# A change to a kernel

A Trainium2 kernel in raw Bass for eight cores. Each change is traced through the code before it is run; then its result is given, and at the end why.

## The inputs

From the reference program:

~~~python
kernel_name = 'mk_dlrm_tower_d1_rec_r8_9563c3'
~~~

The reference program's inputs, by name, type and shape, before any split over the cores:

~~~text
dense_ctx: float32 [2048, 16]
ids: int32 [2048, 39]
tbl_0: float32 [125000, 16]
tbl_1: float32 [125000, 16]
tbl_2: float32 [1250, 16]
tbl_3: float32 [12500, 16]
tbl_4: float32 [12500, 16]
tbl_5: float32 [12500, 16]
tbl_6: float32 [1000, 16]
tbl_7: float32 [125000, 16]
tbl_8: float32 [12500, 16]
tbl_9: float32 [125000, 16]
tbl_10: float32 [1250, 16]
tbl_11: float32 [1250, 16]
tbl_12: float32 [125000, 16]
tbl_13: float32 [1250, 16]
tbl_14: float32 [12500, 16]
tbl_15: float32 [125000, 16]
tbl_16: float32 [1000, 16]
tbl_17: float32 [125000, 16]
tbl_18: float32 [1250, 16]
tbl_19: float32 [125000, 16]
tbl_20: float32 [125000, 16]
tbl_21: float32 [1000, 16]
tbl_22: float32 [1250, 16]
tbl_23: float32 [12500, 16]
tbl_24: float32 [12500, 16]
tbl_25: float32 [1250, 16]
tbl_26: float32 [12500, 16]
tbl_27: float32 [1250, 16]
tbl_28: float32 [1250, 16]
tbl_29: float32 [1000, 16]
tbl_30: float32 [1250, 16]
tbl_31: float32 [125000, 16]
tbl_32: float32 [1250, 16]
tbl_33: float32 [12500, 16]
tbl_34: float32 [1250, 16]
tbl_35: float32 [1000, 16]
tbl_36: float32 [1250, 16]
tbl_37: float32 [1250, 16]
tbl_38: float32 [125000, 16]
W_top1: float32 [272, 512]
b_top1: float32 [512]
W_top2: float32 [512, 256]
b_top2: float32 [256]
W_top3: float32 [256, 1]
L0_rec_w0: float32 [39, 39, 128]
L0_rec_w1: float32 [39, 64, 128]
L0_rec_w2: float32 [39, 64, 128]
L0_rec_b0: float32 [128]
L0_rec_b1: float32 [128]
L0_rec_b2: float32 [128]
~~~

## The kernel

This version passes the check below.

~~~python
from collections import namedtuple
from contextlib import ExitStack
import concourse.bass as bass
from concourse import mybir
F32 = mybir.dt.float32
F32R = mybir.dt.float32r
I32 = mybir.dt.int32
ALU = mybir.AluOpType
ACT = mybir.ActivationFunctionType
AX_X = mybir.AxisListType.X
CORES = 8
P = 128
FIELDS = 39
D = 16
S = 128
HALF = S // 2
ROWS = 256
CHUNKS = 16
CHUNK_ROWS = [ROWS // CHUNKS] * CHUNKS
ROW0 = [sum(CHUNK_ROWS[:c]) for c in range(CHUNKS)]
RW = CHUNK_ROWS[0]
W = RW * D
JT = 3
T0 = 7
ROWS0 = JT * FIELDS
LAST0 = (JT - 1) * FIELDS
PARTS0 = [range(0, 4), range(4, T0)]
XROWS = 64
TK = 20
GT = 5
PARTS = TK // GT
SPLIT = [3, 2, 3, 2]
MAX_SPLIT = max(SPLIT)
SPLITS = sum(SPLIT)
WHOLES = TK - SPLITS
SPLIT_TILES = [(layer, (part + 1) * GT - SPLIT[part] + at) for layer in (1, 2) for part in range(PARTS) for at in range(SPLIT[part])]
WHOLE_TILES = [(layer, part * GT + at) for layer in (1, 2) for part in range(PARTS) for at in range(GT - SPLIT[part])]
PRODS = 5
HIGHS = 5
LOWS = 5
AHEAD = 3
FILLS = PARTS * GT // 2
SLOTS = AHEAD * PARTS
LAG = 2
STEP = P // RW
LOOKUPS = -(-FIELDS // STEP)
N_LOOKUPS = CHUNKS * LOOKUPS
LOOKUP0 = [c * LOOKUPS for c in range(CHUNKS)]
AGAIN = -(-(JT * T0 - 1) // STEP)
GATHER_FIRST = 18
GATHER_EACH = 16
WARM = 24
BRIDGE = 20
Group = namedtuple("Group", "layer chunk part")
def lookups(c):
    return [(f0, min(STEP, FIELDS - f0)) for f0 in range(0, FIELDS, STEP)]
SEL0 = STEP * LOOKUPS
SEL_W = HALF + FIELDS + SEL0
PICK_W = FIELDS + (JT - 1) * T0 + T0 - 1
PAIRED = HALF + FIELDS
SEL_PARTS = 7
def sequence():
    order = [Group(0, 0, part) for part in range(len(PARTS0))]
    for c in range(CHUNKS):
        order += [Group(1, c, part) for part in range(PARTS)]
        after = [Group(0, c + 1, part) for part in range(len(PARTS0))] if c + 1 < CHUNKS else []
        if c == 1:
            order += [Group(2, 0, part) for part in range(2)] + after + [Group(2, 0, part) for part in range(2, PARTS)]
        else:
            order += after + [Group(2, c - 1, part) for part in range(PARTS if c else 0)]
    return order + [Group(2, CHUNKS - 1, part) for part in range(PARTS)]
GROUPS = sequence()
INDEX = {g: n for n, g in enumerate(GROUPS)}
def first_of(layer, c):
    return INDEX[Group(layer, c, 0)]
def last_of(layer, c):
    return INDEX[Group(layer, c, (len(PARTS0) if layer == 0 else PARTS) - 1)]
SUBS = [n for n, g in enumerate(GROUPS) if g.layer]
SUB_OF = {n: s for s, n in enumerate(SUBS)}
def is_stacked(part):
    return part == PARTS - 1
def subs_until(n):
    return sum(m <= n for m in SUBS)
def tiles_in(g):
    return len(PARTS0[g.part]) if g.layer == 0 else GT
def split_at(layer, part):
    return (layer - 1) * SPLITS + sum(SPLIT[:part])
def whole_at(layer, part):
    return (layer - 1) * WHOLES + sum(GT - many for many in SPLIT[:part])
def build(nc, dense_t_in, ids, table, w0_fwd, w0_swp, w12, small, wt1, wt2, out):
    H1 = wt1.shape[1]
    H2 = wt2.shape[1]
    M1, M2 = H1 // P, H2 // P
    ctx = ExitStack()
    with ctx:
        def sb(name, shape, dt=F32):
            return ctx.enter_context(nc.sbuf_tensor(name, shape, dt))
        def bank(name):
            return ctx.enter_context(nc.psum_tensor(name, [P, 512], F32))
        def sem(name):
            return ctx.enter_context(nc.semaphore(name))
        x0_rows = nc.dram_tensor("x0_rows", (CHUNKS * XROWS * W,), F32, kind="Internal")
        w0_sb = sb("w0_sb", [P, T0, S])
        w_whole = sb("w_whole", [P, 2 * WHOLES, S])
        w_high = sb("w_high", [P, 2 * SPLITS, S], F32R)
        w_low = sb("w_low", [P, 2 * SPLITS, S], F32R)
        ids_sb = sb("ids_sb", [P, 2, N_LOOKUPS], I32)
        rows_sb = sb("rows_sb", [P, N_LOOKUPS], I32)
        emb = sb("emb", [P, N_LOOKUPS, D])
        pair0 = sb("pair0", [P, 2, T0, W])
        x0_three = sb("x0_three", [P, 2, W])
        xh = sb("xh", [P, SLOTS, GT, W])
        prod = sb("prod", [P, PRODS, GT, W])
        high = sb("high", [P, HIGHS, MAX_SPLIT + 1, W], F32R)
        low = sb("low", [P, LOWS, MAX_SPLIT, W], F32R)
        direct01 = sb("direct01", [P, 2, W])
        direct2 = sb("direct2", [P, 2, W])
        sum01 = sb("sum01", [P, ROWS])
        sum2 = sb("sum2", [P, ROWS])
        small_sb = sb("small_sb", [P, small.shape[1]])
        dense_t = sb("dense_t", [D, ROWS])
        top_at = (CHUNKS * PARTS) % SLOTS
        top = [xh[:, top_at + i].rearrange("p t w -> p (t w)") for i in range(3)]
        wt1_sb = top[0][:, 0:2 * H1].rearrange("p (k m) -> p k m", m=H1)
        wt1d_sb = top[1][0:D, 0:H1]
        wt2_sb = top[2][:, 0:M1 * H2].rearrange("p (k m) -> p k m", m=H2)
        ident = sb("ident", [P, P])
        sel_sb = sb("sel_sb", [P, SEL_W + PICK_W + RW])
        x0_two = sb("x0_two", [PAIRED, W], F32R)
        h1 = pair0[:, 0, 0:M1, :]
        h2 = pair0[:, 0, M1:M1 + M2, :]
        y_sb = pair0[0:1, 1, 0, :]
        own_row = sel_sb[:, SEL_W + PICK_W:]
        bias_sb = small_sb[:, 0:3]
        bt1_sb = small_sb[:, 3:3 + M1]
        bt2_sb = small_sb[:, 3 + M1:3 + M1 + M2]
        wt3_sb = small_sb[:, 3 + M1 + M2:3 + M1 + 2 * M2].unsqueeze(2)
        PIECES = 2
        stage = [xh[:, 2 * PARTS + i].rearrange("p t w -> p (t w)")[:, 0:SPLITS * S]
                 .rearrange("p (t s) -> p t s", s=S) for i in range(PIECES)]
        placed = xh[:, PARTS]
        picks = low[0:PAIRED].rearrange("p s t w -> p (s t w)")
        pick_xh, pick_pair = picks[:, 0:TK * P], picks[:, TK * P:TK * P + (T0 + 1) * ROWS0]
        w0_swapped = prod[:, PRODS - 1].rearrange("p t w -> p (t w)")[:, 0:T0 * S].rearrange("p (t s) -> p t s", s=S)
        z0, z1, x0_ps, xk1 = bank("z0"), bank("z1"), bank("x0_ps"), bank("xk1")
        late = ctx.enter_context(nc.psum_tensor("z2_xk2", [P, 4 * 512], F32))
        z2 = [late[:, i * 512:(i + 1) * 512] for i in range(2)]
        xk2 = [late[:, i * 512:(i + 1) * 512] for i in range(2, 4)]
        fill_ps = [b[:, 0:2 * W] for b in (x0_ps, z1, xk1, z2[0], z2[1], xk2[0], xk2[1])]
        FILL_BANK = [0, 1, 2, 3, 4, 5, 6, 0, 3, 4]
        FIRST_FILLS = 3
        first_pairs = late[0:ROWS0, 0:T0 * W].rearrange("p (t w) -> p t w", w=W)
        h1_ps = [b[:, 0:ROWS] for b in (z0, z1, xk1, x0_ps)]
        h2_ps = [b[:, 0:ROWS] for b in xk2]
        y_ps = z0[0:1, ROWS:2 * ROWS]
        s_ids = [sem(f"ids_loaded{i}") for i in range(2)]
        s_rows = sem("table_rows_ready")
        s_w0 = sem("w0_loaded")
        s_stage = [sem(f"w_stage_loaded{i}") for i in range(PIECES)]
        s_whole = [sem(f"w_whole_loaded{layer}") for layer in (1, 2)]
        s_ident = sem("identity_made")
        s_selzero = sem("sel_zeroed")
        s_sel = sem("sel_made")
        s_pick = sem("pair_picks_ready")
        s_pickxh = sem("xh_picks_ready")
        s_gather0 = [sem(f"looked_up0_{n}") for n in range(LOOKUPS)]
        s_placed = sem("lookups_placed")
        s_x0col = sem("x0_columns")
        s_x0high = sem("x0_high_ready")
        s_x0low = sem("x0_low_ready")
        s_spread = sem("first_pairs_spread")
        s_three0 = sem("first_x0_three_ready")
        s_fillps = sem("xh_spread")
        s_fill = sem("xh_filled")
        s_small = sem("small_loaded")
        s_w0zero = sem("w0_zeroed")
        s_w0sum = sem("w0_summed")
        s_whigh = sem("w_high_ready")
        s_wlow = sem("w_low_ready")
        s_hzero = sem("lower_halves_zeroed")
        s_gather = [sem(f"looked_up{c}") for c in range(CHUNKS)]
        s_x0 = [sem(f"x0_stored{i}") for i in range(2)]
        s_three = [sem(f"x0_three_loaded{i}") for i in range(2)]
        s_pair0 = [sem(f"pair0_loaded{i}") for i in range(2)]
        s_xh = [sem(f"xh_loaded{slot}") for slot in range(SLOTS)]
        s_x0ps = sem("x0_ps_ready")
        s_xk1 = sem("xk1_ready")
        s_xk2 = sem("xk2_ready")
        s_prod = sem("products_made")
        s_high = sem("highs_made")
        s_low = sem("lows_made")
        s_main = sem("groups_summed")
        s_lowsum = sem("lows_summed")
        s_z = [sem(f"z{layer}_read") for layer in range(3)]
        s_red01 = sem("direct01_reduced")
        s_red2 = sem("direct2_reduced")
        s_top = sem("top_weights_loaded")
        s_h1 = sem("h1_products")
        s_h1a = sem("h1_ready")
        s_h2 = sem("h2_products")
        s_h2a = sem("h2_ready")
        s_y = sem("y_products")
        s_ya = sem("y_ready")
        s_out = sem("out_stored")
        block = ctx.enter_context(nc.Block())
        def x0_at(c, field):
            return (c * XROWS + field) * W
        def xh_slot(c, part):
            return (c * PARTS + part) % SLOTS
        def halves(part):
            many = GT - is_stacked(part)
            pieces = [(0, 0, 2 * part * GT, GT), (HALF, 0, (2 * part + 1) * GT, many)]
            return pieces + [(HALF, many, 2 * part * GT + many, 1)] * (many < GT)
        def xh_loads(c, part):
            return 16 * len(halves(part)) * (c // AHEAD + (c % AHEAD > 0))
        def loads_of(c):
            return (c + 1) // 2
        def z_of(layer, c):
            return (z0, z1, z2[c % 2])[layer][:, 0:W]
        def prod_tiles(n):
            g = GROUPS[n]
            return prod[0:ROWS0 if g.layer == 0 else P, n % PRODS, 0:tiles_in(g), :]
        def prod_sub(s):
            return prod[:, SUBS[s] % PRODS, GT - SPLIT[GROUPS[SUBS[s]].part]:GT, :]
        def high_sub(s):
            part = GROUPS[SUBS[s]].part
            first = MAX_SPLIT + 1 - SPLIT[part] if is_stacked(part) else 0
            return high[:, s % HIGHS, first:first + SPLIT[part], :]
        def low_sub(s):
            return low[:, s % LOWS, 0:SPLIT[GROUPS[SUBS[s]].part], :]
        def piece(i):
            return slice(i * SPLITS, (i + 1) * SPLITS)
        @block.sync
        def _(sp):
            for i, some in enumerate((slice(0, LOOKUPS), slice(LOOKUPS, N_LOOKUPS))):
                sp.dma_start(ids_sb[:, :, some], ids[:, :, some]).then_inc(s_ids[i], 16)
            sp.dma_start(w0_sb[0:ROWS0], w0_fwd).then_inc(s_w0, 16)
            sp.dma_start(w0_swapped[0:ROWS0], w0_swp).then_inc(s_w0, 16)
            def load_weights(i):
                first, last = i * SPLITS, (i + 1) * SPLITS - 1
                sp.dma_start(stage[i][:, 0:SPLITS - 1], w12[:, first:last, :]).then_inc(s_stage[i], 16)
                for lo in (0, HALF):
                    sp.dma_start(stage[i][lo:lo + HALF, SPLITS - 1:SPLITS], w12[0:HALF, last:last + 1, :]
                                 ).then_inc(s_stage[i], 16)
                sp.dma_start(w_whole[:, i * WHOLES:(i + 1) * WHOLES, :],
                             w12[:, 2 * SPLITS + i * WHOLES:2 * SPLITS + (i + 1) * WHOLES, :]
                             ).then_inc(s_whole[i], 16)
            sp.wait_ge(s_gather0[1], 16)
            for i in range(PIECES):
                load_weights(i)
            def store_x0(c):
                sp.wait_ge(s_gather[c], 16 * LOOKUPS)
                full, used = LOOKUPS - 1, RW * lookups(c)[-1][1]
                for field, n0, n1, rows in ((0, 0, full, P), (0, full, LOOKUPS, used), (FIELDS, 0, AGAIN, P)):
                    sp.dma_start(bass.AP(x0_rows, x0_at(c, field) + n0 * P * D, [[D, rows], [P * D, n1 - n0], [1, D]]),
                                 emb[0:rows, LOOKUP0[c] + n0:LOOKUP0[c] + n1, :]).then_inc(s_x0[c % 2], 16)
            def wait_stored(c):
                sp.wait_ge(s_x0[c % 2], 16 * 3 * loads_of(c))
            def load_pair0(c):
                wait_stored(c)
                if c >= 2:
                    sp.wait_ge(s_prod, last_of(0, c - 2) + 1)
                    if c > 2:
                        sp.wait_ge(s_x0ps, c - 2)
                for j in range(JT):
                    sp.dma_start(x0_three[j * FIELDS:(j + 1) * FIELDS, c % 2, :],
                                 bass.AP(x0_rows, x0_at(c, 0), [[W, FIELDS], [1, W]])).then_inc(s_three[c % 2], 16)
                for j in range(JT):
                    sp.dma_start(pair0[j * FIELDS:(j + 1) * FIELDS, c % 2],
                                 bass.AP(x0_rows, x0_at(c, j * T0), [[W, FIELDS], [1, T0 * W]])
                                 ).then_inc(s_pair0[c % 2], 16)
            def load_xh(c, part):
                slot = xh_slot(c, part)
                for lo, t, field, many in halves(part):
                    sp.dma_start(xh[lo:lo + HALF, slot, t:t + many, :],
                                 bass.AP(x0_rows, x0_at(c, field), [[0, HALF], [1, many * W]])
                                 ).then_inc(s_xh[slot], 16)
            store_x0(1)
            for c in range(1, AHEAD):
                load_pair0(c)
                sp.wait_ge(s_x0col, 1)
                if c == AHEAD - 1:
                    sp.wait_ge(s_wlow, PIECES)
                for part in range(PARTS):
                    if part == PARTS // 2:
                        store_x0(c + 1)
                    load_xh(c, part)
            for c in range(3, CHUNKS):
                load_pair0(c)
                if c + 1 < CHUNKS:
                    store_x0(c + 1)
                for part in range(PARTS):
                    sp.wait_ge(s_prod, INDEX[Group(2, c - AHEAD, part)] + 1)
                    load_xh(c, part)
            for part in range(3):
                sp.wait_ge(s_prod, INDEX[Group(2, CHUNKS - AHEAD, part)] + 1)
                if part == 0:
                    sp.dma_start(wt1_sb, wt1[0:2 * P, :].rearrange("(k p) m -> p k m", p=P)).then_inc(s_top, 16)
                elif part == 1:
                    sp.dma_start(wt1d_sb, wt1[2 * P:2 * P + D, :]).then_inc(s_top, 16)
                else:
                    sp.dma_start(wt2_sb, wt2.rearrange("(k p) m -> p k m", p=P)).then_inc(s_top, 16)
            sp.wait_ge(s_ya, 1)
            sp.dma_start(out.rearrange("b o -> o b"), y_sb).then_inc(s_out, 16)
            sp.wait_ge(s_out, 16)
        @block.gpsimd
        def _(pool):
            def look_up(at):
                pool.indirect_dma_start(emb[:, at, :], None, table,
                                        bass.IndirectOffsetOnAxis(ap=rows_sb[:, at:at + 1], axis=0)
                                        ).then_inc(s_gather[at // LOOKUPS] if at >= LOOKUPS else s_gather0[at], 16)
            pool.memset(ident[:], 0.0).then_inc(s_ident, 1)
            pool.wait_ge(s_ident, 1)
            pool.affine_select(ident[:], ident[:], [[-1, P]], ALU.not_equal, 1.0, base=0, channel_multiplier=1
                               ).then_inc(s_ident, 1)
            for i, some in enumerate((slice(0, LOOKUPS), slice(LOOKUPS, N_LOOKUPS))):
                pool.wait_ge(s_ids[i], 16)
                pool.tensor_tensor(rows_sb[:, some], ids_sb[:, 0, some], ids_sb[:, 1, some], ALU.add).then_inc(s_rows, 1)
                pool.wait_ge(s_rows, i + 1)
                for n in range(some.start, min(some.stop, GATHER_FIRST)):
                    look_up(n)
            at = GATHER_FIRST
            for s in range(len(SUBS)):
                pool.wait_ge(s_high, s + 1)
                if s == 0:
                    pool.wait_ge(s_fillps, FILLS)
                    pool.wait_ge(s_hzero, 1)
                if s >= LOWS:
                    pool.wait_ge(s_lowsum, s - LOWS + 1)
                pool.tensor_tensor(low_sub(s), prod_sub(s), high_sub(s).bitcast(F32), ALU.subtract).then_inc(s_low, 1)
                if at < N_LOOKUPS and (s < GATHER_EACH or s % (2 * PARTS) < LOOKUPS):
                    look_up(at)
                    at += 1
        @block.scalar
        def _(act):
            act.wait_ge(s_ids[0], 16)
            act.dma_start(small_sb[:], small).then_inc(s_small, 16)
            act.dma_start(dense_t[:], dense_t_in).then_inc(s_small, 16)
            act.wait_ge(s_sel, SEL_PARTS)
            def pick_from(first, pattern):
                return bass.AP(sel_sb, SEL_W + first, [[SEL_W + PICK_W + RW, PAIRED]] + pattern)
            act.activation(pick_pair[:, 0:ROWS0].rearrange("p (j f) -> p j f", f=FIELDS),
                           pick_from(0, [[0, JT], [1, FIELDS]]), ACT.Copy).then_inc(s_pick, 1)
            act.activation(pick_pair[:, ROWS0:].rearrange("p (t j f) -> p t j f", j=JT, f=FIELDS),
                           pick_from(0, [[1, T0], [T0, JT], [1, FIELDS]]), ACT.Copy).then_inc(s_pick, 1)
            for part in range(PARTS):
                act.activation(pick_xh[:, part * GT * P:(part + 1) * GT * P]
                               .rearrange("p (t h k) -> p t h k", h=2, k=HALF),
                               pick_from(2 * part * GT, [[1, GT], [GT, 2], [0, HALF]]), ACT.Copy).then_inc(s_pickxh, 1)
            act.wait_ge(s_pickxh, PARTS)
            act.activation(pick_xh[:, (TK - 1) * P:].rearrange("p (h k) -> p h k", k=HALF),
                           pick_from(2 * (PARTS - 1) * GT + GT - 1, [[0, 2], [0, HALF]]), ACT.Copy).then_inc(s_pickxh, 1)
            def fill(i):
                act.wait_ge(s_fillps, i + 1)
                act.activation(xh[:, 0:PARTS].rearrange("p s t w -> p (s t w)")[:, 2 * i * W:2 * (i + 1) * W],
                               fill_ps[FILL_BANK[i]], ACT.Copy).then_inc(s_fill, 1)
            def split_weights(i):
                act.wait_ge(s_stage[i], 3 * 16)
                act.activation(w_high[:, piece(i), :], stage[i], ACT.Copy).then_inc(s_whigh, 1)
            act.activation(high[0:HALF, :, MAX_SPLIT, :], sel_sb[0:HALF, 0:1].unsqueeze(2).broadcast_to([HALF, HIGHS, W]),
                           ACT.Copy).then_inc(s_hzero, 1)
            act.wait_ge(s_x0col, 1)
            act.activation(x0_two[:], z1[0:PAIRED, 0:W], ACT.Copy).then_inc(s_x0high, 1)
            act.wait_ge(s_spread, 1)
            act.activation(x0_three[0:ROWS0, 0, :], x0_ps[0:ROWS0, 0:W], ACT.Copy).then_inc(s_three0, 1)
            for i in range(FIRST_FILLS):
                fill(i)
            split_weights(0)
            act.wait_ge(s_small, 2 * 16)
            def relu(dst, layer, c, lo, hi):
                return act.activation(dst, z_of(layer, c)[lo:hi], ACT.Relu, bias=bias_sb[lo:hi, layer:layer + 1])
            def copy_x0(c):
                act.wait_ge(s_three[c % 2], 16 * JT * loads_of(c))
                act.wait_ge(s_prod, last_of(0, c - 1) + 1)
                if c == 1:
                    act.wait_ge(s_fill, FILLS)
                act.activation(x0_ps[0:ROWS0, 0:W], x0_three[0:ROWS0, c % 2, :], ACT.Copy).then_inc(s_x0ps, 1)
            def activate0(c):
                act.wait_ge(s_main, last_of(0, c) + 1)
                if c == 0:
                    act.wait_ge(s_fill, FIRST_FILLS)
                else:
                    act.wait_ge(s_prod, last_of(1, c - 1) + 1)
                relu(xk1[0:HALF, 0:W], 0, c, 0, HALF)
                relu(xk1[HALF:S, 0:W], 0, c, 0, HALF).then_inc(s_xk1, 1)
                if c >= 2:
                    act.wait_ge(s_red01, c - 1)
                relu(direct01[0:HALF, c % 2, :], 0, c, HALF, S).then_inc(s_z[0], 1)
            def activate1(c):
                act.wait_ge(s_lowsum, subs_until(last_of(1, c)))
                if c >= 2:
                    act.wait_ge(s_prod, last_of(2, c - 2) + 1)
                relu(xk2[c % 2][0:HALF, 0:W], 1, c, 0, HALF)
                relu(xk2[c % 2][HALF:S, 0:W], 1, c, 0, HALF).then_inc(s_xk2, 1)
                relu(direct01[HALF:S, c % 2, :], 1, c, HALF, S).then_inc(s_z[1], 1)
            def activate2(c):
                act.wait_ge(s_lowsum, subs_until(last_of(2, c)))
                if c >= 2:
                    act.wait_ge(s_red2, c - 1)
                relu(direct2[:, c % 2, :], 2, c, 0, S).then_inc(s_z[2], 1)
            for n, g in enumerate(GROUPS):
                if g.layer:
                    s = SUB_OF[n]
                    act.wait_ge(s_prod, n + 1)
                    if s >= HIGHS:
                        act.wait_ge(s_main, SUBS[s - HIGHS] + 1)
                        act.wait_ge(s_low, s - HIGHS + 1)
                    both = SPLIT[g.part] - is_stacked(g.part)
                    if is_stacked(g.part):
                        act.activation(high_sub(s)[HALF:P, both, :], prod_sub(s)[HALF:P, both, :], ACT.Copy)
                    act.activation(high_sub(s)[:, 0:both, :], prod_sub(s)[:, 0:both, :], ACT.Copy).then_inc(s_high, 1)
                for c in range(CHUNKS):
                    if c and n == first_of(0, c) - (3 if c > 1 else 1):
                        copy_x0(c)
                    if n == min(last_of(0, c) + LAG, first_of(1, c) - 1):
                        activate0(c)
                        if c == 0:
                            for i in range(FIRST_FILLS, FILLS):
                                fill(i)
                    if c == 0 and n == last_of(1, 0):
                        split_weights(1)
                    if n == min(last_of(1, c) + LAG + 2, first_of(2, c) - 1):
                        activate1(c)
                    if n == min(last_of(2, c) + LAG + 2, len(GROUPS) - 1):
                        activate2(c)
            for m in range(M1):
                act.wait_ge(s_h1, m + 1)
                act.activation(h1[:, m, :], h1_ps[m], ACT.Relu, bias=bt1_sb[:, m:m + 1]).then_inc(s_h1a, 1)
            for m in range(M2):
                act.wait_ge(s_h2, m + 1)
                act.activation(h2[:, m, :], h2_ps[m], ACT.Relu, bias=bt2_sb[:, m:m + 1]).then_inc(s_h2a, 1)
            act.wait_ge(s_y, 1)
            act.activation(y_sb, y_ps, ACT.Copy).then_inc(s_ya, 1)
        @block.vector
        def _(dve):
            def place(n):
                rows = P if n < LOOKUPS - 1 else RW * lookups(0)[-1][1]
                dve.wait_ge(s_gather0[n], 16)
                dve.tensor_tensor(placed[0:rows, n, :].rearrange("p (b d) -> p b d", d=D),
                                  emb[0:rows, n, :].unsqueeze(1).broadcast_to([rows, RW, D]),
                                  own_row[0:rows].unsqueeze(2).broadcast_to([rows, RW, D]), ALU.mult
                                  ).then_inc(s_placed, 1)
            def low_weights(i):
                dve.wait_ge(s_whigh, i + 1)
                dve.tensor_tensor(w_low[:, piece(i), :], stage[i], w_high[:, piece(i), :].bitcast(F32),
                                  ALU.subtract).then_inc(s_wlow, 1)
            dve.memset(sel_sb[:], 0.0).then_inc(s_selzero, 1)
            dve.wait_ge(s_selzero, 1)
            dve.wait_ge(s_ident, 2)
            for dst, groups in ((own_row, "p (g b) -> p b g"), (sel_sb[:, SEL0:SEL0 + STEP], "p (g b) -> p g b"),
                                (sel_sb[:, SEL0 + HALF:SEL0 + HALF + STEP], "p (g b) -> p g b")):
                dve.tensor_reduce(dst, ident[:].rearrange(groups, b=RW), AX_X, ALU.add).then_inc(s_sel, 1)
            for lo, hi in ((0, HALF), (HALF, PAIRED)):
                for at in range(0, PICK_W, FIELDS):
                    many = min(FIELDS, PICK_W - at)
                    dve.tensor_copy(sel_sb[lo:hi, SEL_W + at:SEL_W + at + many], ident[lo:hi, lo:lo + many]
                                    ).then_inc(s_sel, 1)
            dve.wait_ge(s_sel, SEL_PARTS)
            for n in range(LOOKUPS):
                place(n)
            dve.wait_ge(s_x0high, 1)
            dve.tensor_tensor(x0_two[HALF:PAIRED], z1[HALF:PAIRED, 0:W], x0_two[HALF:PAIRED].bitcast(F32),
                              ALU.subtract).then_inc(s_x0low, 1)
            dve.wait_ge(s_w0, 32)
            dve.memset(w0_swapped[0:FIELDS, 0, :], 0.0).then_inc(s_w0zero, 1)
            dve.wait_ge(s_w0zero, 1)
            dve.tensor_tensor(w0_sb[0:ROWS0], w0_sb[0:ROWS0], w0_swapped[0:ROWS0], ALU.add).then_inc(s_w0sum, 1)
            dve.wait_ge(s_w0sum, 1)
            def multiply(n):
                g = GROUPS[n]
                many = tiles_in(g)
                if g.layer == 0 and g.chunk == 0:
                    dve.wait_ge(s_spread, 2 + g.part)
                    dve.wait_ge(s_three0, 1)
                    tiles = PARTS0[g.part]
                    rows, one = ROWS0, first_pairs[:, tiles[0]:tiles[0] + many, :]
                    other = x0_three[0:ROWS0, 0, :]
                elif g.layer == 0:
                    dve.wait_ge(s_pair0[g.chunk % 2], 16 * JT * loads_of(g.chunk))
                    dve.wait_ge(s_x0ps, g.chunk)
                    tiles = PARTS0[g.part]
                    rows, one = ROWS0, pair0[0:ROWS0, g.chunk % 2, tiles[0]:tiles[0] + many, :]
                    other = x0_ps[0:ROWS0, 0:W]
                else:
                    slot = xh_slot(g.chunk, g.part)
                    rows, one = P, xh[:, slot]
                    if g.chunk:
                        dve.wait_ge(s_xh[slot], xh_loads(g.chunk, g.part))
                    else:
                        dve.wait_ge(s_fill, -(-GT * (g.part + 1) // 2))
                    dve.wait_ge((None, s_xk1, s_xk2)[g.layer], g.chunk + 1)
                    other = (None, xk1, xk2[g.chunk % 2])[g.layer][:, 0:W]
                if n >= PRODS:
                    dve.wait_ge(s_main, n - PRODS + 1)
                    if subs_until(n - PRODS):
                        dve.wait_ge(s_low, subs_until(n - PRODS))
                dve.tensor_tensor(prod_tiles(n), one, other.unsqueeze(1).broadcast_to([rows, many, W]),
                                  ALU.mult).then_inc(s_prod, 1)
            def reduce01(c):
                dve.wait_ge(s_z[0], c + 1)
                dve.wait_ge(s_z[1], c + 1)
                dve.tensor_reduce(sum01[:, ROW0[c]:ROW0[c] + RW],
                                  direct01[:, c % 2, :].rearrange("s (b d) -> s b d", d=D), AX_X, ALU.add
                                  ).then_inc(s_red01, 1)
            def reduce2(c):
                dve.wait_ge(s_z[2], c + 1)
                dve.tensor_reduce(sum2[:, ROW0[c]:ROW0[c] + RW],
                                  direct2[:, c % 2, :].rearrange("s (b d) -> s b d", d=D), AX_X, ALU.add
                                  ).then_inc(s_red2, 1)
            for n in range(len(GROUPS)):
                multiply(n)
                if n == last_of(0, 0):
                    low_weights(0)
                if n == last_of(1, 0):
                    low_weights(1)
                for c in range(CHUNKS):
                    if n == min(last_of(1, c) + LAG + 5, len(GROUPS) - 1):
                        reduce01(c)
                    if n == min(last_of(2, c) + LAG + 5, len(GROUPS) - 1):
                        reduce2(c)
        @block.tensor
        def _(pe):
            def sum_main(n):
                g = GROUPS[n]
                acc = z_of(g.layer, g.chunk)
                first = g.part == 0
                free = g.chunk - 1 if g.layer == 2 else g.chunk
                if first and free > 0:
                    pe.wait_ge(s_z[g.layer], free)
                pe.wait_ge(s_prod, n + 1)
                if g.layer == 0:
                    for at, t in enumerate(PARTS0[g.part]):
                        rows = LAST0 if t == T0 - 1 else ROWS0
                        mm = pe.matmul(acc, w0_sb[0:rows, t, :], prod_tiles(n)[0:rows, at, :],
                                       start=first, stop=t == T0 - 1)
                        first = False
                    mm.then_inc(s_main, 1)
                    return
                many = GT - SPLIT[g.part]
                if g.chunk == 0 and first:
                    pe.wait_ge(s_whole[g.layer - 1], 16)
                    pe.wait_ge(s_wlow, g.layer)
                for at in range(many):
                    pe.matmul(acc, w_whole[:, whole_at(g.layer, g.part) + at, :],
                              prod_tiles(n)[:, at, :], start=first, stop=False)
                    first = False
                s = SUB_OF[n]
                pe.wait_ge(s_high, s + 1)
                for at in range(SPLIT[g.part] - is_stacked(g.part)):
                    for w in (w_high, w_low):
                        mm = pe.matmul(acc, w[:, split_at(g.layer, g.part) + at, :], high_sub(s)[:, at, :],
                                       start=False, stop=False)
                mm.then_inc(s_main, 1)
            def sum_lows(n):
                g = GROUPS[n]
                if g.layer == 0:
                    return
                s = SUB_OF[n]
                pe.wait_ge(s_low, s + 1)
                for at in range(SPLIT[g.part]):
                    mm = pe.matmul(z_of(g.layer, g.chunk), w_high[:, split_at(g.layer, g.part) + at, :],
                                   low_sub(s)[:, at, :], start=False, stop=False)
                if is_stacked(g.part):
                    mm = pe.matmul(z_of(g.layer, g.chunk), w_low[:, split_at(g.layer, g.part) + at, :],
                                   low_sub(s)[:, at, :], start=False, stop=True)
                mm.then_inc(s_lowsum, 1)
            def mlp_dense():
                pe.wait_ge(s_small, 2 * 16)
                pe.wait_ge(s_top, 3 * 16)
                pe.wait_ge(s_z[0], CHUNKS)
                pe.wait_ge(s_z[1], CHUNKS)
                for m in range(M1):
                    pe.matmul(h1_ps[m], wt1d_sb[:, m * P:(m + 1) * P], dense_t[:], start=True, stop=False)
            def spread(dst, picked):
                return pe.matmul(dst, picked, x0_two[:], start=True, stop=True)
            def fill(i):
                for at in range(2):
                    t = 2 * i + at
                    mm = spread(fill_ps[FILL_BANK[i]][:, at * W:(at + 1) * W], pick_xh[:, t * P:(t + 1) * P])
                mm.then_inc(s_fillps, 1)
            pe.wait_ge(s_ident, 2)
            for _ in range(WARM):
                pe.matmul(xk1[:, 0:P], ident[:], ident[:], start=True, stop=True)
            pe.wait_ge(s_pick, 2)
            pe.wait_ge(s_sel, SEL_PARTS)
            for n in range(LOOKUPS):
                pe.wait_ge(s_placed, n + 1)
                rows = P if n < LOOKUPS - 1 else RW * lookups(0)[-1][1]
                mm = pe.matmul(z1[0:PAIRED, 0:W], sel_sb[0:rows, SEL0 - n * STEP:SEL0 - n * STEP + PAIRED],
                               placed[0:rows, n, :], start=n == 0, stop=n == LOOKUPS - 1)
            mm.then_inc(s_x0col, 1)
            pe.wait_ge(s_x0low, 1)
            spread(x0_ps[0:ROWS0, 0:W], pick_pair[:, 0:ROWS0]).then_inc(s_spread, 1)
            for tiles in PARTS0:
                for t in tiles:
                    mm = spread(first_pairs[:, t, :], pick_pair[:, (t + 1) * ROWS0:(t + 2) * ROWS0])
                mm.then_inc(s_spread, 1)
            pe.wait_ge(s_pickxh, PARTS + 1)
            for i in range(FIRST_FILLS):
                if FILL_BANK[i] == 0:
                    pe.wait_ge(s_three0, 1)
                fill(i)
            pe.wait_ge(s_w0sum, 1)
            for part in range(len(PARTS0)):
                sum_main(part)
                for i in range(FIRST_FILLS + 2 * part, FIRST_FILLS + 2 * (part + 1)):
                    fill(i)
            for i in range(FIRST_FILLS + 2 * len(PARTS0), FILLS):
                pe.wait_ge(s_fill, FILL_BANK.index(FILL_BANK[i]) + 1)
                fill(i)
            for _ in range(BRIDGE):
                pe.matmul(z1[:, 0:P], ident[:], ident[:], start=True, stop=True)
            for n, g in enumerate(GROUPS):
                if n == first_of(2, CHUNKS - 1):
                    for late in range(n - LAG, n):
                        sum_lows(late)
                    mlp_dense()
                if n > last_of(0, 0):
                    sum_main(n)
                if n >= LAG and not first_of(2, CHUNKS - 1) <= n < first_of(2, CHUNKS - 1) + LAG:
                    sum_lows(n - LAG)
            for late in range(len(GROUPS) - LAG, len(GROUPS)):
                sum_lows(late)
            pe.wait_ge(s_red01, CHUNKS)
            for m in range(M1):
                pe.matmul(h1_ps[m], wt1_sb[:, 0, m * P:(m + 1) * P], sum01[:], start=False, stop=False)
            pe.wait_ge(s_red2, CHUNKS)
            for m in range(M1):
                cols = slice(m * P, (m + 1) * P)
                pe.matmul(h1_ps[m], wt1_sb[:, 1, cols], sum2[:], start=False, stop=True).then_inc(s_h1, 1)
            for m in range(M2):
                for k in range(M1):
                    pe.wait_ge(s_h1a, k + 1)
                    mm = pe.matmul(h2_ps[m], wt2_sb[:, k, m * P:(m + 1) * P], h1[:, k, :],
                                   start=k == 0, stop=k == M1 - 1)
                mm.then_inc(s_h2, 1)
            for k in range(M2):
                pe.wait_ge(s_h2a, k + 1)
                mm = pe.matmul(y_ps, wt3_sb[:, k, :], h2[:, k, :], start=k == 0, stop=k == M2 - 1)
            mm.then_inc(s_y, 1)
def kernel(**inputs):
    import numpy as np
    import concourse.bacc as bacc
    from concourse.bass_utils import run_bass_kernel_spmd
    inputs = {name: np.ascontiguousarray(a) for name, a in inputs.items()}
    tables = [inputs[f"tbl_{f}"] for f in range(FIELDS)]
    starts = np.cumsum([0] + [t.shape[0] for t in tables[:-1]])
    batch_row = np.zeros((P, N_LOOKUPS), np.int64)
    field = np.zeros((P, N_LOOKUPS), np.int64)
    for c in range(CHUNKS):
        for n, (f0, many) in enumerate(lookups(c)):
            p = np.arange(P) % (CHUNK_ROWS[c] * many)
            batch_row[:, LOOKUP0[c] + n] = ROW0[c] + p % CHUNK_ROWS[c]
            field[:, LOOKUP0[c] + n] = f0 + p // CHUNK_ROWS[c]
    i = np.arange(ROWS0)
    t = np.arange(T0)
    here = np.broadcast_to((i % FIELDS)[:, None], (ROWS0, T0))
    there = (here + T0 * (i // FIELDS)[:, None] + t[None, :]) % FIELDS
    w0 = inputs["L0_rec_w0"]
    h = 2 * GT * (np.arange(TK) // GT) + np.arange(TK) % GT + GT * (np.arange(P) // HALF)[:, None]
    tile_row = np.minimum(h, FIELDS - 1) * HALF + np.arange(P)[:, None] % HALF
    tiles = {layer: inputs[f"L0_rec_w{layer}"].reshape(FIELDS * HALF, S)[tile_row] for layer in (1, 2)}
    w12 = np.stack([tiles[layer][:, t] for layer, t in SPLIT_TILES + WHOLE_TILES], axis=1)
    offsets = starts[field].astype(inputs["ids"].dtype)
    shared = {
        "table": np.concatenate(tables, axis=0),
        "w0_fwd": np.ascontiguousarray(w0[here, there]),
        "w0_swp": np.ascontiguousarray(w0[there, here]),
        "w12": np.ascontiguousarray(w12),
        "small": np.ascontiguousarray(np.concatenate([inputs[name].reshape(-1, P) for name in (
            "L0_rec_b0", "L0_rec_b1", "L0_rec_b2", "b_top1", "b_top2", "W_top3")]).T),
        **{name: inputs[name] for name in ("W_top1", "W_top2")},
    }
    maps = []
    for core in range(CORES):
        own = slice(core * ROWS, (core + 1) * ROWS)
        maps.append({"dense_t": np.ascontiguousarray(inputs["dense_ctx"][own].T),
                     "ids": np.stack([inputs["ids"][own][batch_row, field], offsets], axis=1), **shared})
    nc = bacc.Bacc("TRN2", target_bir_lowering=False, num_devices=CORES)
    aps = [nc.dram_tensor(f"in_{name}_dram", a.shape, mybir.dt.from_np(a.dtype), kind="ExternalInput").ap()
           for name, a in maps[0].items()]
    out = nc.dram_tensor("out_0_dram", (ROWS, 1), F32, kind="ExternalOutput").ap()
    build(nc, *aps, out)
    r = run_bass_kernel_spmd(nc, [{f"in_{name}_dram": a for name, a in m.items()} for m in maps],
                             core_ids=list(range(CORES)))
    return np.concatenate([r.results[core]["out_0_dram"] for core in range(CORES)], axis=0)
~~~

## The check

Each version is built for the chip and then run in the instruction-level simulator with its race detector on. The run must end, and the outputs must be finite and agree with the reference within bounds. A version can fail by a data race, a semaphore race, a deadlock, NaN or inf, wrong values, a read of memory that it has not written, or a refusal by the build. The simulator fills memory that was never written with NaN and refuses most reads of bytes that still belong to an earlier tile.

## Change 1, to the kernel above

~~~diff
--- before.py
+++ after.py
@@ -47,7 +47,8 @@
 N_LOOKUPS = CHUNKS * LOOKUPS
 LOOKUP0 = [c * LOOKUPS for c in range(CHUNKS)]
 AGAIN = -(-(JT * T0 - 1) // STEP)
-GATHER_FIRST = 18
+GATHER_FIRST = 15
+UNDER_WAY = [LOOKUPS, 2, 1, 1]
 GATHER_EACH = 16
 WARM = 24
 BRIDGE = 20
@@ -309,6 +310,11 @@
                 pool.indirect_dma_start(emb[:, at, :], None, table,
                                         bass.IndirectOffsetOnAxis(ap=rows_sb[:, at:at + 1], axis=0)
                                         ).then_inc(s_gather[at // LOOKUPS] if at >= LOOKUPS else s_gather0[at], 16)
+            def wait_looked_up(at):
+                if at < LOOKUPS:
+                    pool.wait_ge(s_gather0[at], 16)
+                else:
+                    pool.wait_ge(s_gather[at // LOOKUPS], 16 * (at % LOOKUPS + 1))
             pool.memset(ident[:], 0.0).then_inc(s_ident, 1)
             pool.wait_ge(s_ident, 1)
             pool.affine_select(ident[:], ident[:], [[-1, P]], ALU.not_equal, 1.0, base=0, channel_multiplier=1
@@ -318,6 +324,8 @@
                 pool.tensor_tensor(rows_sb[:, some], ids_sb[:, 0, some], ids_sb[:, 1, some], ALU.add).then_inc(s_rows, 1)
                 pool.wait_ge(s_rows, i + 1)
                 for n in range(some.start, min(some.stop, GATHER_FIRST)):
+                    if n >= LOOKUPS:
+                        wait_looked_up(n - UNDER_WAY[n // LOOKUPS])
                     look_up(n)
             at = GATHER_FIRST
             for s in range(len(SUBS)):
~~~

### Trace

1. The diff, hunk by hunk.
   - Constants: `GATHER_FIRST` falls from 18 to 15, and `UNDER_WAY = [LOOKUPS, 2, 1, 1]` is new.
   - Pool helper: `wait_looked_up(at)` waits on `s_gather0[at]` for 16, or on `s_gather[at // LOOKUPS]` for `16 * (at % LOOKUPS + 1)`.
   - Pool start loop: for `n >= LOOKUPS` it calls `wait_looked_up(n - UNDER_WAY[n // LOOKUPS])` before `look_up(n)`. No buffer, bank or shape changes.

2. The numbers. RW = 256/16 = 16, STEP = 128/16 = 8, LOOKUPS = ceil(39/8) = 5, N_LOOKUPS = 80. The slices are 0..4 and 5..79, so the first loop issues n = 0..4 with no new wait and the second issues n = 5..14. `n // LOOKUPS` is 1 for 5..9 and 2 for 10..14. Only entries 2 and 1 of `UNDER_WAY` are used, and no index runs out.

3. Does the smaller `GATHER_FIRST` still issue every lookup? 65 remain from at = 15. SUBS has 16·2·4 = 128 entries. s < 16 gives 16 slots, and s = 16..127 gives 14·5 = 70, so 86 slots cover 65. All 80 lookups are issued.

4. Could the later lookups close a cycle with SP? `store_x0(1)` and `store_x0(2)` need lookups 5..14, all in the start loop. `store_x0(3)` needs 19, now issued at s = 4, group (1,1,0). That group needs xh of chunk 1; SP's `load_xh(1, ...)` for it precedes `store_x0(3)`. `store_x0(4)` needs 24 at s = 9, group (2,0,1), whose xh is the chunk-0 fill. From then on chunk C ends at s = 19 + 8(C−6), for C = 6 that is (2,1,3), whose loads lie chunks before. SP waits for Pool work that needs no load behind that store, so no cycle arises.

5. The new waits on the first chunk's semaphores. n = 5 waits for lookup 3: `pool.wait_ge(s_gather0[3], 16)`. n = 6 waits for `s_gather0[4]`. Each has one incrementing DMA, `s_gather0[at] ... 16`, so 16 means exactly that lookup landed. These two hold.

6. n = 7 waits for lookup 5: `s_gather[1]` at 16·(0+1) = 16. Which increments can be in flight? `look_up(5)` and `look_up(6)` were both issued, and both carry `.then_inc(s_gather[1], 16)`. At n = 6 the wait was only for lookup 4, so nothing had confirmed 5. Can 16 be reached without 5 complete? The Trainium skill's DMA page says a DMA's 16 increments come from engines that finish independently, and that when two in-flight DMAs share a semaphore, the later one's early completions can fill the count. So lookup 6, or a mixture of 5 and 6, can meet the wait meant for 5.

7. Does issue from a single Pool queue rescue it? Both gathers go through the software descriptor path, over up to 16 SDMA engines. The same page says nothing orders DMAs across the engines. No other wait stands between n = 6 and n = 7. The value 16 is therefore an ambiguous intermediate count.

8. The following trips repeat it. n = 8 waits for 32 with 5, 6 and 7 issued, while 48 is possible. n = 9 waits for 48 with 5..8 issued. n = 10 uses distance 1 and waits for lookup 9: `s_gather[1]` at 80, the full count, which is unambiguous. n = 11 waits for `s_gather[2]` at 16 with only lookup 10 issued, which is exact; n = 12..14 go on one at a time. So distance 1 is sound, and the distance-2 trips 7, 8 and 9 are not.

9. Does the ambiguity corrupt data? Pool reads nothing from `emb` after these waits. Chunk 1's store waits for `16 * LOOKUPS` = 80, all five lookups. Values and buffers stay ordered, and the waits end because the lookups are already issued. What is left is the semaphore fault itself, which the check reports on its own. Outside Pool's start loop `s_gather` is waited on only at its full count, and chunk 0 has a semaphore per lookup.

10. Weighing: no deadlock, no bad index, no changed values. The only fault is the wait on `s_gather[1]` for 16 before lookup 7, with lookups 5 and 6 both able to meet it; program order alone puts both increments outstanding there. The forecast is a semaphore race at that wait.

Verdict before the run: it fails with a semaphore race (chance of passing: 8 in 100).

### Result

The version failed with a semaphore race.

~~~text
SemaphoreRace: Pool (I-494) waits for semaphore $133 looked_up1 >= 16, which can be met by Pool (I-487) (incremented it to 16) and also by Pool (I-491) (incremented it to 32): on hardware the wait may pass after either.
~~~

## Trying a fix

Step 6 found it: `looked_up1` is `s_gather[1]`, and its wait for 16 can be met by lookup 5 (I-487) or lookup 6 (I-491). Step 8 gives the same slip before lookups 8 and 9. Distance 2 needs one semaphore per chunk-1 lookup, with `store_x0(1)` awaiting all five.

~~~diff
--- before.py
+++ after.py
@@ -165,5 +165,5 @@
         s_pick = sem("pair_picks_ready")
         s_pickxh = sem("xh_picks_ready")
-        s_gather0 = [sem(f"looked_up0_{n}") for n in range(LOOKUPS)]
+        s_gather0 = [sem(f"looked_up{n // LOOKUPS}_{n % LOOKUPS}") for n in range(2 * LOOKUPS)]
         s_placed = sem("lookups_placed")
         s_x0col = sem("x0_columns")
@@ -251,5 +251,9 @@
                 load_weights(i)
             def store_x0(c):
-                sp.wait_ge(s_gather[c], 16 * LOOKUPS)
+                if c == 1:
+                    for n in range(LOOKUPS, 2 * LOOKUPS):
+                        sp.wait_ge(s_gather0[n], 16)
+                else:
+                    sp.wait_ge(s_gather[c], 16 * LOOKUPS)
                 full, used = LOOKUPS - 1, RW * lookups(c)[-1][1]
                 for field, n0, n1, rows in ((0, 0, full, P), (0, full, LOOKUPS, used), (FIELDS, 0, AGAIN, P)):
@@ -310,7 +314,7 @@
                 pool.indirect_dma_start(emb[:, at, :], None, table,
                                         bass.IndirectOffsetOnAxis(ap=rows_sb[:, at:at + 1], axis=0)
-                                        ).then_inc(s_gather[at // LOOKUPS] if at >= LOOKUPS else s_gather0[at], 16)
+                                        ).then_inc(s_gather[at // LOOKUPS] if at >= 2 * LOOKUPS else s_gather0[at], 16)
             def wait_looked_up(at):
-                if at < LOOKUPS:
+                if at < 2 * LOOKUPS:
                     pool.wait_ge(s_gather0[at], 16)
                 else:
~~~

Each semaphore of lookups 0 to 9 now has one incrementing DMA, so every wait for 16 is exact. Chunk 2 keeps distance 1, where the next increment is ordered after the wait. The full count of 80 becomes five waits on SP, which cover all of `emb` that `store_x0(1)` reads. Five more semaphores are allocated, within the 256 on the core, of which some are reserved. No wait depends on a later lookup, so a deadlock is unlikely. Chance of passing: 93 in 100.

The patched version passed the check.

The run confirms that the patched version passes the check; it was not run on a chip. The patch cures the fault and keeps distance 2 in chunk 1. One semaphore per lookup is enough, but distance 2 does not need that many, as the text before the patch says: by the rule, two semaphores used in turn would do, since the next increment on each would be issued only after the wait for the one before. At n = 10 Pool now waits on the semaphore of lookup 9, where before it waited for the count of 80. The waits before lookups 8 and 9 were never tested alone. `s_gather[1]`, like `s_gather[0]`, is now unused.

## Why change 1 failed

The deciding rule comes from the message and from the Trainium skill's DMA page: two DMAs in flight that share a semaphore can fill each other's count. Before the change, Pool had no wait on a partial count, and SP waited for the full count of each chunk that it stores.

On a chip the wait could pass early, but it only throttles gathers: Pool reads none of that `emb` data after it, and `store_x0(1)` still waited for 80. The printed lines show no data harm.

The trace in hindsight. Steps 6 and 7 decided it.

Step 4 is false in one place: "From then on", said after chunk 4, takes in chunk 5, but the formula holds only from chunk 6. Chunk 5 ends with lookup 29 at s = 14, in `Group(1, 2, 2)`, where the formula gives 11. For chunk 6 the step is right: s = 0..15 issue 15..30 and s = 16..20 issue 31..35, so lookup 34 goes out at s = 19, in `Group(2, 1, 3)`. Its conclusion about order is unaffected.

Step 10 is too narrow where it calls the wait for 16 "the only fault": by the rule the waits for 32 and 48 are ambiguous too, as step 8 found.

The failing run settles the doubt over the wait for 16. It does not show whether the waits for 32 and 48 (n = 8, 9) would also be reported; by the same rule they likely would. The patched version replaced all three together, so its pass does not tell them apart.

To carry over. When waits are added to limit how many DMAs are under way, look at each increment on the same semaphore that a wait does not count. It is safe when it is ordered after the wait, or after the increments that the wait counts; when it is ordered after neither, the count is ambiguous. Earlier increments that the wait does count do no harm: in chunk 2 the wait for 32 before lookup 12 counts lookups 10 and 11, and lookup 12 is issued only after it.
